# A change to a kernel

A Trainium2 kernel in raw Bass. Each change is traced through the code before it is run; then its result is given, and at the end why.

## The inputs

From the reference program:

~~~python
kernel_name = 'mk_prb_d4_jaxref_r8_d48a6e'
~~~

The reference program's inputs, by name, type and shape:

~~~text
L0_attn_x: float32 [4, 512, 128]
L0_attn_Wq: float32 [128, 128]
L0_attn_Wk: float32 [128, 128]
L0_attn_Wv: float32 [128, 128]
L0_attn_Wo: float32 [128, 128]
L0_attn_W_down_kv: float32 [128, 32]
L0_attn_W_up_k: float32 [32, 128]
L0_attn_W_up_v: float32 [32, 128]
L0_ffn_U1: float32 [128, 32]
L0_ffn_V1: float32 [32, 512]
L0_ffn_b1: float32 [512]
L0_ffn_U2: float32 [512, 32]
L0_ffn_V2: float32 [32, 128]
L0_ffn_b2: float32 [128]
L1_attn_u: float32 [128]
L1_attn_W: float32 [384, 128]
L1_attn_b: float32 [384]
L1_attn_gamma: float32 [128]
L1_attn_beta: float32 [128]
L1_ffn_w_gate: float32 [352, 128]
L1_ffn_w_up: float32 [352, 128]
L1_ffn_w_down: float32 [128, 352]
L2_attn_basis_q: float32 [32, 128]
L2_attn_phase_q: float32 [128, 32]
L2_attn_amp_q: float32 [128, 32]
L2_attn_basis_k: float32 [32, 128]
L2_attn_phase_k: float32 [128, 32]
L2_attn_amp_k: float32 [128, 32]
L2_attn_basis_v: float32 [32, 128]
L2_attn_phase_v: float32 [128, 32]
L2_attn_amp_v: float32 [128, 32]
L2_attn_basis_o: float32 [32, 128]
L2_attn_phase_o: float32 [128, 32]
L2_attn_amp_o: float32 [128, 32]
L2_ffn_router_w: float32 [128, 32]
L2_ffn_w_gate: float32 [32, 128, 96]
L2_ffn_w_up: float32 [32, 128, 96]
L2_ffn_w_down: float32 [32, 96, 128]
L2_ffn_sh_gate: float32 [128, 256]
L2_ffn_sh_up: float32 [128, 256]
L2_ffn_sh_down: float32 [256, 128]
L2_ffn_sh_gate_w: float32 [128, 1]
L3_attn_wq: float32 [128, 128]
L3_attn_bq: float32 [128]
L3_attn_wk: float32 [128, 128]
L3_attn_bk: float32 [128]
L3_attn_wv: float32 [128, 128]
L3_attn_bv: float32 [128]
L3_attn_wo: float32 [128, 128]
L3_attn_bo: float32 [128]
L3_attn_rot_cos: float32 [512, 4]
L3_attn_rot_sin: float32 [512, 4]
L3_ffn_Wg: float32 [128, 16]
L3_ffn_W1: float32 [16, 128, 256]
L3_ffn_b1: float32 [16, 256]
L3_ffn_W11: float32 [16, 128, 256]
L3_ffn_b11: float32 [16, 256]
L3_ffn_W2: float32 [16, 256, 128]
L3_ffn_b2: float32 [16, 128]
L3_ffn_Ws1: float32 [128, 512]
L3_ffn_bs1: float32 [512]
L3_ffn_Ws11: float32 [128, 512]
L3_ffn_bs11: float32 [512]
L3_ffn_Ws2: float32 [512, 128]
L3_ffn_bs2: float32 [128]
~~~

## The kernel

This version passes the check below. Parts that the changes do not touch are left out, as marked.

~~~python
import numpy as np
from contextlib import ExitStack
import concourse.bass as bass
from concourse import mybir
F32 = mybir.dt.float32
BF16 = mybir.dt.bfloat16
I32 = mybir.dt.int32
ALU = mybir.AluOpType
ACT = mybir.ActivationFunctionType
AX = mybir.AxisListType
NB, S, D = 4, 512, 128
NT = NB * S // 128
H, DH = 16, 8
C0 = 10000.0
MAGIC = 12582912.0
NEG = -3.0e38
CH2 = 26
CH3 = 36
class Queues:
    def __init__(self, nc, ctx):
        self.nc, self.ctx = nc, ctx
        self.names = ("pe", "dve", "act", "pool", "sp")
        self.sem = {n: ctx.enter_context(nc.semaphore("q_" + n)) for n in self.names}
        self.count = {n: 0 for n in self.names}
        self.todo = {n: [] for n in self.names}
        self.seen = {n: {} for n in self.names}
# ... lines 27 to 45 left out
    def _put(self, en, fn, deps, inc):
        waits = self._waits(en, deps)
        def go(e):
            for sem, val in waits:
                e.wait_ge(sem, val)
            ins = fn(e)
            if inc is not None:
                ins.then_inc(*inc)
        self.todo[en].append(go)
    def call(self, en, fn, *deps):
        self.wait_only(en, *deps)
        self.todo[en].append(fn)
    def last(self, en):
        return (en, self.sem[en], self.count[en]) if self.count[en] else None
    def op(self, en, fn, *deps):
        self.count[en] += 1
        self._put(en, fn, deps, (self.sem[en], 1))
        return (en, self.sem[en], self.count[en])
    def quiet(self, en, fn, *deps):
        self._put(en, fn, deps, None)
    def group(self, name):
        return [name, self.ctx.enter_context(self.nc.semaphore("d_" + name)), 0]
    def dma(self, en, grp, out, in_, *deps, **kw):
        grp[2] += 16
        self._put(en, lambda e: e.dma_start(out, in_, **kw), deps, (grp[1], 16))
        return (grp[0], grp[1], grp[2])
    def wait_only(self, en, *deps):
        waits = self._waits(en, deps)
        def go(e):
            for sem, val in waits:
                e.wait_ge(sem, val)
        self.todo[en].append(go)
    def run(self, block):
        @block.tensor
        def _(e):
            for f in self.todo["pe"]:
                f(e)
        @block.vector
        def _(e):
            for f in self.todo["dve"]:
                f(e)
        @block.scalar
        def _(e):
            for f in self.todo["act"]:
                f(e)
        @block.gpsimd
        def _(e):
            for f in self.todo["pool"]:
                f(e)
        @block.sync
        def _(e):
            for f in self.todo["sp"]:
                f(e)
def program(nc, T, out):
    with ExitStack() as ctx:
        build(nc, ctx, T, out)
def build(nc, ctx, T, out):
    q = Queues(nc, ctx)
    def sb(name, shape, dt=F32):
        return ctx.enter_context(nc.sbuf_tensor(name, shape, dt))
    def dve(fn, *deps, chain=True):
        return q.op("dve", fn, *deps, q.last("dve") if chain else None)
    def act(fn, *deps, chain=True):
        return q.op("act", fn, *deps, q.last("act") if chain else None)
    def pool(fn, *deps, chain=True):
        return q.op("pool", fn, *deps, q.last("pool") if chain else None)
    def pe(fn, *deps):
        return q.op("pe", fn, *deps)
    def peq(fn, *deps):
        q.quiet("pe", fn, *deps)
    def mm(o, l, r, st=True, sp=True):
        return lambda e: e.matmul(o, l, r, start=st, stop=sp)
    def copy(en, o, i, *deps, chain=True):
        if en == "act":
            return act(lambda e: e.copy(o, i), *deps, chain=chain)
        if en == "pool":
            return pool(lambda e: e.tensor_copy(o, i), *deps, chain=chain)
        return dve(lambda e: e.tensor_copy(o, i), *deps, chain=chain)
    def tt(o, a, b, op, *deps, chain=True):
        return dve(lambda e: e.tensor_tensor(o, a, b, op), *deps, chain=chain)
    def ts(o, a, s1, s2, op0, op1, *deps, chain=True):
        if op1 is None:
            return dve(lambda e: e.tensor_scalar(o, a, s1, None, op0), *deps, chain=chain)
        return dve(lambda e: e.tensor_scalar(o, a, s1, s2, op0, op1), *deps, chain=chain)
    def stt(o, a, s, b, op0, op1, *deps, chain=True):
        return dve(lambda e: e.scalar_tensor_tensor(out=o, in0=a, scalar=s, in1=b, op0=op0, op1=op1),
                   *deps, chain=chain)
    def actf(o, i, f, *deps, chain=True, **kw):
        return act(lambda e: e.activation(o, i, f, **kw), *deps, chain=chain)
    X = sb("X", [128, NT, D])
    XN = sb("XN", [128, NT, D])
    XT = sb("XT", [128, NB * S])
    YT = XN[:, :, :].rearrange("p n d -> p (n d)")
    RA = sb("RA", [128, 22528])
    RB = sb("RB", [128, 13824])
    PR = [RA[:, 12288 + 2048 * i:12288 + 2048 * i + 2048].rearrange("p (a k) -> p a k", a=4) for i in range(5)]
# ... lines 142 to 146 left out
    QK = sb("QK", [128, 2, 512])
# ... lines 148 to 153 left out
    R = sb("R", [128, 512])
# ... lines 155 to 162 left out
    rs = sb("rs", [128, NT])
    W4 = sb("W4", [128, 4, 128])
    W5 = sb("W5", [128, 3, 128])
    wsm = sb("wsm", [128, 512])
# ... lines 167 to 169 left out
    PS = ctx.enter_context(nc.psum_tensor("PS", [128, 8, 512], F32))
    bank = [PS[:, i, :] for i in range(8)]
    free = [[] for _ in range(8)]
# ... lines 173 to 202 left out
    Y = RB[:, 2048:4096].rearrange("p (u j k) -> p u j k", u=2, j=2)
# ... lines 204 to 210 left out
    d_ones = nc.dram_tensor("d_ones", (3, 4, 512), BF16, kind="Internal").ap()
    t_ones = q.dma("sp", q.group("ones"), d_ones.rearrange("c h t -> (c h t)").rearrange("(p k) -> p k", p=128), oneb[:, 0:48], t_on1)
    NT2, NT3 = 96, 48
    xd = [nc.dram_tensor(f"xd{i}", (n * 128, 128), F32, kind="Internal").ap() for i, n in enumerate((NT2, NT3))]
    yd = [nc.dram_tensor(f"yd{i}", (n * 128, 128), F32, kind="Internal").ap() for i, n in enumerate((NT2, NT3))]
# ... lines 216 to 222 left out
    def stats(src, deps):
        for n in range(NT):
            dve(lambda e, n=n: e.bn_stats(st[:, n, :], src[:, n, :]), deps, chain=False)
        t = q.last("dve")
        for n in range(NT):
            dve(lambda e, n=n: e.bn_aggr(mv[:, n, :], st[:, n, :]), t, chain=False)
        t = ts(sd[:, :], mv[:, :, 1], 1e-5, None, ALU.add, None)
        t = act(lambda e: e.sqrt(sd[:, :], sd[:, :]), t)
        return dve(lambda e: e.reciprocal(rs[:, :], sd[:, :]), t)
    def norm(src, dst, deps):
        t = stats(src, deps)
        toks = []
        for n in range(NT):
            toks.append(ts(dst[:, n, :], src[:, n, :], mv[:, n, 0:1], rs[:, n:n + 1], ALU.subtract, ALU.mult, t, chain=False))
        return toks
    def transpose4(bk, srcs, deps):
        for j, s in enumerate(srcs):
            fn = lambda e, j=j, s=s: e.transpose(bank[bk][0:s.shape[-1], j * 128:j * 128 + s.shape[0]], s, ident[0:s.shape[0], 0:s.shape[0]])
            if j == len(srcs) - 1:
                t = pe(fn, deps, free[bk], t_c)
            else:
                peq(fn, deps, free[bk], t_c)
        return t
    def to_features(src, dst, toks, more=None):
        res = []
        for i in range(4):
            bk = 4 + i
            t = transpose4(bk, [src[:, 4 * i + j, :] for j in range(4)], toks[4 * i:4 * i + 4])
            t = copy("act" if i % 2 else "dve", dst[:, 512 * i:512 * i + 512], bank[bk], t, more, chain=False)
            free[bk] = [t]
            res.append(t)
        return res
    xl = [[] for _ in range(NT)]
    def back_to_x(b, src, dep, bk):
        t = transpose4(bk, [src[:, 128 * j:128 * j + 128] for j in range(4)], [dep])
        xv = X[:, 4 * b:4 * b + 4, :].rearrange("p n d -> p (n d)")
        t2 = tt(xv, bank[bk], xv, ALU.add, t, xl[4 * b:4 * b + 4])
        free[bk] = [t2]
        for j in range(4):
            xl[4 * b + j] = [t2]
        return t, t2
    scr = [nc.dram_tensor(f"scr{i}", (128, 3, 2, 512), BF16, kind="Internal").ap() for i in range(8)]
    scr3 = [nc.dram_tensor(f"scr3{i}", (8, 3, 2, 16, 16, 32), BF16, kind="Internal").ap() for i in range(4)]
    def split_to_dram(layer, b, toks):
        g1 = q.group(f"s{layer * 4 + b}")
        en = pool if layer == 0 else dve
# ... lines 269 to 279 left out
    g_stk = [q.group(f"k{i}") for i in range(4)]
    def stack(layer, n, t_w, wait_buf):
        b, u = n // 4, n % 4
        g2 = g_stk[u]
        for c in range(9):
            for w in range(2):
# ... lines 286 to 288 left out
                else:
                    src = scr3[b][:, part, w, 4 * u:4 * u + 4, :, :].rearrange("d h g t -> d h (g t)")
                t_r = q.dma("sp", g2, stk[8 * c:8 * c + 8, u, w, :, :], src, t_w, wait_buf)
        if layer:
            t_r = q.dma("sp", g2, stk[72:75, u, 1, :, :], d_ones, t_ones, wait_buf)
        return t_r
    def spin(g):
        try:
            next(g)
            return True
        except StopIteration:
            return False
# ... lines 301 to 307 left out
        t2 = dve(lambda e: e.reciprocal(rl[:, :, :], v[:, :, :, 8]), t, st.get("rl"), chain=False)
# ... lines 309 to 312 left out
        free[7] = [t3]
# ... lines 314 to 322 left out
        free[7] = [t]
# ... lines 324 to 327 left out
    def turn():
        turns[0] = 6 - turns[0]
        return turns[0]
    def attention(layer, prep, finish, begin, rate=0.0, moe=None):
# ... lines 332 to 345 left out
        def unit(n):
            return (n // 4) % 4, n % 4
# ... lines 348 to 402 left out
        def exps0(n, u):
            pb, nb = n % 3, n % 4
            for j in range(2):
                qt = 2 * u + j
                t4 = actf(PR[pb][:, qt, :], Y[:, u, j, :], ACT.Exp, st[("y", u)], p_free[pb], chain=False, bias=nm[:, nb, qt:qt + 1])
            exp_t.setdefault(n, []).append(t4)
            y_free[u] = t4
            nm_free[(nb, u)] = t4
# ... lines 411 to 425 left out
        def stage0(n, k):
            for u in range(2):
                if n < total:
                    scores0(n, u)
                if 0 <= k < total:
                    turn0(k, u)
                if n < total:
                    exps0(n, u)
                for kt in (2 * u, 2 * u + 1):
                    value_matmuls(k, kt)
        def rowmax(n, qt):
            u, h = unit(n)
            g = n // 4
            bk = turn()
            t = pe(mm(bank[bk], stk[0:72, u, 0, h, 128 * qt:128 * qt + 128], stk[0:72, u, 1, h, :]), ready[n // 4], free[bk])
            c = 4 * (n % 4) + qt
            t = dve(lambda e: e.tensor_reduce(nmx[:, g % 3, c:c + 1], bank[bk], AX.X, ALU.max, negate=True),
                    t, nm_free.get(g % 3), chain=False)
            free[bk] = [t]
            st["nm"] = t
            if n % 4 == 3 and qt == 3:
                loading.append(maxima(g))
        def weights(n, kt):
            u, h = unit(n)
            bk = 1 + 4 * (kt % 2)
            t = pe(mm(bank[bk], stk[0:75, u, 1, h, 128 * kt:128 * kt + 128], stk[0:75, u, 0, h, :]), m_ready[n // 4], free[bk])
            t = actf(PR[n % 5][:, kt, :], bank[bk], ACT.Exp, t, slot_free[n % 5], chain=False)
            free[bk] = [t]
            evac_t.setdefault(n, []).append(t)
            st_free[n // 4] = q.last("pe")
        def stage2(n, k):
            for i in range(4):
                if n < total:
                    rowmax(n, i)
                if 0 <= k < total:
                    weights(k, i)
                value_matmuls(k, i)
                advance(rate)
        def advance(n):
            st["credit"] += n
            while st["credit"] >= 1.0:
                st["credit"] -= 1.0
                for m in moe:
                    spin(m)
        def load(b):
            old = st.get("tw")
            for x in prep(b, st):
                if st.get("tw") is not old:
                    written[b] = st["tw"]
                    while st["n"] < 16 * (b - 1) + lag:
                        yield
                yield
            written[b] = st["tw"]
            vready[b] = st["tv"]
        lag = 2 if layer == 0 else 8
        nslot = 6 if layer == 0 else 5
        slots = (lambda n: pt_slot[n % 6]) if layer == 0 else (lambda n: PR[n % 5])
        st["credit"] = 0.0
        st["n"] = 0
        for x in load(0):
            pass
        ready[0] = stack(lidx, 0, written[0], list(begin))
        yield
        for n in range(total + lag + 2):
            k = n - lag
            st["n"] = n
            if n < total:
                if n % 16 == 1 and n // 16 + 1 < 4:
                    loading.append(load(n // 16 + 1))
                u = n // 4 + 1
                if n % 4 == 0 and u < 16:
                    ready[u] = stack(lidx, u, written[u // 4], [st_free.get(u - 4), begin])
            (stage0 if layer == 0 else stage2)(n, k)
            for gs in (running, loading):
                for g in list(gs):
                    if not spin(g):
                        gs.remove(g)
        while running:
            for g in list(running):
                if not spin(g):
                    running.remove(g)
        for m in moe or ():
            while spin(m):
                pass
    tn = norm(X, XN, [t_x])
    xt = to_features(XN, XT, tn)
    t_wkv = tt(W4[:, 1, :], W4[:, 1, :], W4[:, 2, :], ALU.add, t_c)
    def bs(b):
        return slice(512 * b, 512 * b + 512)
# ... lines 515 to 518 left out
    for b in range(4):
        t = pe(mm(bank[0][0:32, :], U1, XT[:, bs(b)]), xt[b], t_w0, free[0])
        tp = copy("dve", R[0:32, :], bank[0][0:32, :], t, tprev)
        free[0] = [tp]
# ... lines 523 to 532 left out
        free[3] = [t]
        t2 = copy("dve", OT4[0:32, :], R[32:64, :], t, tprev)
# ... lines 535 to 537 left out
        free[0] = [t]
# ... lines 539 to 544 left out
        free[7] = [t1]
        yield
        t = pe(mm(bank[7], W4[:, 1, :], XT[:, bs(b)]), t_wkv, free[7])
        t2 = copy("act", R[:, :], bank[7], t, st.get("r"), tprev)
        free[7] = [t2]
# ... lines 550 to 552 left out
        t2 = copy("act", lat, bank[7][0:32, :], t, st.get("lat"))
        free[7] = [t2]
        yield
        t = pe(mm(bank[7], Wuk, lat), t2, free[7])
        t3 = copy("act", QK[:, 1, :], bank[7], t)
        free[7] = [t3]
# ... lines 559 to 565 left out
        free[7] = [tv]
# ... lines 567 to 569 left out
    def finish0(b, dep, state):
        t = pe(mm(bank[7], W4[:, 3, :], OTf[:, :]), dep, free[7])
        state["otf"] = t
        t = tt(fin[:, :], bank[7], YT[:, bs(b)], ALU.add, t, state.get("fin"))
        free[7] = [t]
        yield
        t, t2 = back_to_x(b, fin, t, 7)
        state["fin"] = t
        xdone.append(t2)
# ... lines 579 to 614 left out
    tn = norm(X, XN, [xdone])
    XM = RA[:, 16640:18688].rearrange("p (n d) -> p n d", n=16)
# ... lines 617 to 622 left out
        free[bk] = [t]
# ... lines 624 to 627 left out
    free[0] = [t_wt1]
# ... lines 629 to 632 left out
    SC = RA[:, 16400:16432].rearrange("p (u k) -> p u k", u=2)
# ... lines 634 to 688 left out
        free[0] = [t]
# ... lines 690 to 692 left out
    free[0] = [t_wq]
# ... lines 694 to 721 left out
        free[6] = [t]
        back_to_x(b, fin, t, 7)
    x1 = q.last("dve")
    pe1, act1, dve1 = q.last("pe"), q.last("act"), q.last("dve")
# ... lines 726 to 736 left out
    rw = wsm[:, 0:33]
# ... lines 738 to 747 left out
        t_w2a = q.dma("sp", g_w2a, am[:, 32 * i:32 * i + 32], T["L2_attn_amp_" + n])
    tn = norm(X, XN, [x1])
    xt = to_features(XN, XT, tn)
    TWO_PI = 2.0 * np.pi
# ... lines 752 to 770 left out
    t_wt2 = copy("dve", woT2[:, :], bank[0][0:32, 128:256], tp)
    tp = transpose4(1, [bas[0:96, 0, :], bas[0:32, 1, :]], [t_w2a])
    copy("dve", baT2[:, 0:96], bank[1][:, 0:96], tp)
    t_wt2 = copy("dve", baT2[:, 96:128], bank[1][:, 128:160], tp)
    free[0] = free[1] = [t_wt2]
    t_wt2b = q.last("pe")
    resT = R[0:96, :]
    def prep2(b, st):
        buf, w_v = b % 2, st.get(("v", b % 2))
        t = pe(mm(bank[7][0:96, :], baT2[:, 0:96], XT[:, bs(b)]), xt[b], t_wt2, free[7])
        t0 = copy("act", resT[:, :], bank[7][0:96, :], t, st.get("res"))
        free[7] = [t0]
        yield
        t = pe(mm(bank[7], wT2[0:32, :], resT[0:32, :]), t0, free[7])
        t1 = act(lambda e: e.mul(QK[:, 0, :], bank[7], DH ** -0.5), t, st.get("qk"))
        free[7] = [t1]
        yield
        t = pe(mm(bank[7], wT2[32:64, :], resT[32:64, :]), free[7])
        t3 = copy("act", QK[:, 1, :], bank[7], t)
        free[7] = [t3]
        tq, st["tw"] = split_to_dram(1, b, [t1, t3, st.get("parts")])
        st["qk"], st["parts"] = tq, st["tw"]
        yield
        for j in range(4):
            t = pe(mm(bank[7][:, 128 * j:128 * j + 128], resT[64:96, 128 * j:128 * j + 128], wT2[64:96, :]), free[7])
        st["res"] = t
        tv = copy("dve", V9[:, buf, :, :, 0:8], bank[7].rearrange("p (a h d) -> p a h d", a=4, d=8), t, w_v)
        free[7] = [tv]
        st["tv"] = tv
    x2 = []
    def finish2(b, dep, state):
        t = pe(mm(bank[7][0:32, :], baT2[:, 96:128], OTf[:, :]), dep, free[7])
        state["otf"] = t
        t = copy("dve", lat, bank[7][0:32, :], t, state.get("lat"))
        free[7] = [t]
        yield
        t = pe(mm(bank[7], woT2[:, :], lat), t, free[7])
        state["lat"] = t
        t = copy("act", fin[:, :], bank[7], t, state.get("fin"))
        free[7] = [t]
        yield
        t, t2 = back_to_x(b, fin, t, 7)
        state["fin"] = t
        x2.append(t2)
    begin2, beside2 = [pe1, act1, dve1], []
    att2 = attention(2, prep2, finish2, begin2, 2.2, beside2)
    next(att2)
    IDX = RA[:, 8192:8256].bitcast(I32).rearrange("p (n j) -> p n j", j=4)
    WJ = RA[:, 8256:8320].rearrange("p (n j) -> p n j", j=4)
    TE = RA[0:1, 8320:8416].bitcast(I32)
    SG = RA[:, 8416:8432]
    XG = RA[:, 8448:9216].rearrange("p (u t k) -> p u t k", u=3, t=2)
    XGT = RA[:, 9216:9472].rearrange("p (u k) -> p u k", u=2)
    HB = RA[:, 9472:9984].rearrange("p (u k) -> p u k", u=2)
    HT = RA[:, 9984:10496].rearrange("p (u c k) -> p u c k", u=2, c=2)
    YO = RA[:, 10496:10880].rearrange("p (u k) -> p u k", u=3)
    BI = RA[0:54, 10880:11136].bitcast(BF16)
    SELB = RA[0:54, 11136:12288].bitcast(BF16)
    LG = RA[:, 12288:14336]
    RT = RA[0:33, 14336:14848]
    VS = RA[:, 14848:15360]
    EQ = RA[:, 15360:15872]
    MB = RA[:, 15872:16128].bitcast(BF16)
    MC = RA[:, 16128:16416].bitcast(BF16)
    CN = RA[:, 16416:16544].rearrange("p (u e) -> p u e", u=4)
    CM = RA[0:1, 16640:19712]
    V8 = RA[:, 19712:19840].rearrange("p (n e) -> p n e", n=16)
    def routing(ne, k, w, ncol, ntile, wdeps, xt, prior, extra):
        L = LG[:, 0:16 * 40].rearrange("p (n e) -> p n e", n=16)
        E = LG[:, 640:640 + 16 * 36].rearrange("p (n e) -> p n e", n=16)
        M = LG[:, 1280:1280 + 16 * 40].rearrange("p (n e) -> p n e", n=16)
        M8 = LG[:, 1920:2048].rearrange("p (n e) -> p n e", n=16)
        ex = 8 - k
        for n in range(16):
            t = pe(mm(bank[2][:, 33 * (n % 8):33 * (n % 8) + ncol], XT[:, 128 * n:128 * n + 128], w), wdeps, xt, free[2])
            if n % 8 == 7:
                t = copy("dve", L[:, n - 7:n + 1, 0:ncol], bank[2][:, 0:264].rearrange("p (n e) -> p n e", n=8)[:, :, 0:ncol], t, prior)
                free[2] = [t]
        if ncol > ne:
            t = actf(E[:, :, ne], L[:, :, ne], ACT.Sigmoid, t)
            ts(SG[:, :], E[:, :, ne], 0.5, None, ALU.mult, None, t)
# ... lines 852 to 858 left out
        tt(M[:, :, 0:ne], L[:, :, 0:ne], M[:, :, 0:ne], ALU.not_equal)
        t = tt(L[:, :, 0:ne], L[:, :, 0:ne], mxv.broadcast_to([128, 16, ne]), ALU.subtract)
        t_e = actf(E[:, :, 0:ne], L[:, :, 0:ne], ACT.Exp, t)
        m3 = M[:, :, 0:ne]
# ... lines 863 to 867 left out
        for n in range(16):
            t = tt(mc[:, ne * (n + 1):ne * (n + 2)], mc[:, ne * n:ne * (n + 1)], mb[:, ne * n:ne * (n + 1)], ALU.add)
        pe(mm(bank[2][:, 0:16 * ne], trib[:, :], mb, True, False), t, t_tri, free[2])
        t_r = pe(mm(bank[2][:, 0:16 * ne], oneb[:, :], mc[:, 0:16 * ne], False, True), t_on1)
        t = pe(mm(bank[3][:, 0:ne], oneb[:, :], mc[:, 16 * ne:17 * ne]), free[3])
        til, inc, bas_, on_ = [CN[:, i, 0:ne] for i in range(4)]
        t = ts(til, bank[3][:, 0:ne], 1.0 / 128.0, 0.49609375, ALU.mult, ALU.add, t)
        free[3] = [t]
        ts(til, til, MAGIC, None, ALU.add, None)
        ts(til, til, MAGIC, None, ALU.subtract, None)
        dve(lambda e: e.memset(on_, 1.0))
        dve(lambda e: e.tensor_tensor_scan(inc, on_, til, 0.0, ALU.mult, ALU.add))
        tt(bas_, inc, til, ALU.subtract)
        ts(bas_, bas_, 128.0, 1.0, ALU.mult, ALU.add)
        vs = VS[:, 0:16 * ne].rearrange("p (n e) -> p n e", e=ne)
        t = tt(vs, bank[2][:, 0:16 * ne].rearrange("p (n e) -> p n e", e=ne), bas_.unsqueeze(1).broadcast_to([128, 16, ne]), ALU.add, t_r)
        free[2] = [t]
        t = tt(vs, vs, m3, ALU.mult)
        for n in range(16):
            dve(lambda e, n=n: e.max(V8[:, n, :], vs[:, n, :]), t, chain=False)
        ts(EQ[:, 0:16 * k].rearrange("p (n j) -> p n j", j=k), V8[:, :, 0:k], -1.0, None, ALU.add, None)
        t_ix = copy("dve", IDX[:, :, 0:k], EQ[:, 0:16 * k].rearrange("p (n j) -> p n j", j=k))
        cm = CM[:, 0:ntile * ne].rearrange("p (i e) -> p i e", e=ne)
        tt(cm, irow[0:1, 0:ntile].unsqueeze(2).broadcast_to([1, ntile, ne]), inc[0:1, :].unsqueeze(1).broadcast_to([1, ntile, ne]), ALU.is_ge)
        dve(lambda e: e.tensor_reduce(EQ[0:1, 0:ntile], cm, AX.X, ALU.add))
        ts(EQ[0:1, 0:ntile], EQ[0:1, 0:ntile], float(ne - 1), None, ALU.min, None)
        t_te = copy("dve", TE[:, 0:ntile], EQ[0:1, 0:ntile])
        ev = E[:, :, 0:ne]
        tt(ev, ev, m3, ALU.mult, t_e)
        dve(lambda e: e.tensor_reduce(sd[:, :], ev, AX.X, ALU.add))
        dve(lambda e: e.reciprocal(rs[:, :], sd[:, :]))
        t_w = tt(ev, ev, rs[:, :].unsqueeze(2).broadcast_to([128, 16, ne]), ALU.mult)
        eq = EQ[:, 0:16 * ne].rearrange("p (n e) -> p n e", e=ne)
        for j in range(k):
            tt(eq, vs, V8[:, :, j:j + 1].broadcast_to([128, 16, ne]), ALU.is_equal)
            tt(eq, eq, ev, ALU.mult)
            dve(lambda e, j=j: e.tensor_reduce(WJ[:, :, j], eq, AX.X, ALU.add))
        t = ts(WJ[:, :, 0:k], WJ[:, :, 0:k], 0.5, None, ALU.mult, None)
        if extra is not None:
            for i in range(4):
                t2 = transpose4(2 + i % 2, [E[:, 4 * i + j, 0:ne] for j in range(4)], [t_w])
                t2 = copy("act", RT[0:ne, :], bank[2 + i % 2][0:ne, :], t2, q.last("pe"))
                free[2 + i % 2] = [t2]
                for j in range(4):
                    n = 4 * i + j
                    peq(mm(bank[4][:, 128 * j:128 * j + 128], RT[0:ne, 128 * j:128 * j + 128], extra[0], True, False), t2, free[4])
                    t3 = pe(mm(bank[4][:, 128 * j:128 * j + 128], extra[1], extra[2], False, True), extra[3])
                xv = X[:, 4 * i:4 * i + 4, :].rearrange("p n d -> p (n d)")
                t3 = tt(xv, bank[4], xv, ALU.add, t3, xl[4 * i:4 * i + 4])
                free[4] = [t3]
                for j in range(4):
                    xl[4 * i + j] = [t3]
        return [t_ix, t_te, t]
    beg3 = [pe1, act1, dve1, t_wt2, t_wt2b]
    g_w3a = q.group("w3a")
    for i, n in enumerate("qkvo"):
        q.dma("sp", g_w3a, W4[:, i, :], T["L3_attn_w" + n], beg3)
    brow = row1[:, 0:512]
    for i, n in enumerate("qkv"):
        q.dma("sp", g_w3a, brow[:, 128 * i:128 * i + 128], T["L3_attn_b" + n].rearrange("(p c) -> p c", p=1))
    wg3 = wsm[:, 64:80]
    q.dma("sp", g_w3a, wg3, T["L3_ffn_Wg"], beg3)
    BFt = RA[0:18, 19840:20352]
    BPt = RA[0:18, 20352:21120].bitcast(BF16).rearrange("p (c k) -> p c k", c=3)
    SLt = RA[0:54, 21120:22272]
    g_b3 = q.group("b3")
    for c, n in enumerate(("1", "11")):
        q.dma("sp", g_b3, BFt[0:16, 256 * c:256 * c + 256], T["L3_ffn_b" + n], beg3)
        q.dma("sp", g_b3, BFt[16:18, 256 * c:256 * c + 256], T["L3_ffn_bs" + n].rearrange("(s i) -> s i", s=2), beg3)
    t_sl = None
    for i in range(2):
        t = q.dma("sp", g_b3, SLt, T["k_sel3"][:, 1152 * i:1152 * i + 1152], beg3, t_sl)
        t_sl = pool(lambda e, i=i: e.tensor_copy(SELB[:, 1152 * i:1152 * i + 1152], SLt[:, :]), t)
    t_b3 = t
    t = pool(lambda e: e.tensor_copy(BPt[:, 0, :], BFt[:, :]), t_b3)
    t = pool(lambda e: e.tensor_tensor(BFt[:, :], BFt[:, :], BPt[:, 0, :], ALU.subtract), t)
    t = pool(lambda e: e.tensor_copy(BPt[:, 1, :], BFt[:, :]), t)
    t = pool(lambda e: e.tensor_tensor(BPt[:, 2, :], BFt[:, :], BPt[:, 1, :], ALU.subtract), t)
    d_b3 = nc.dram_tensor("d_b3", (3, 18, 512), BF16, kind="Internal").ap()
    g_b3b = q.group("b3b")
    t = q.dma("sp", g_b3b, d_b3.rearrange("c e k -> e c k"), BPt[:, :, :], t)
    t_b3 = q.dma("sp", g_b3b, BI, d_b3.rearrange("c e k -> (c e) k"), t)
    b2w = W5[0:16, 2, :]
    q.dma("sp", g_w3a, b2w, T["L3_ffn_b2"], beg3)
    bo_, bs2_ = wsm[0:1, 96:224], wsm[0:1, 224:352]
    q.dma("sp", g_w3a, bo_, T["L3_attn_bo"].rearrange("(p c) -> p c", p=1))
    q.dma("sp", g_w3a, bs2_, T["L3_ffn_bs2"].rearrange("(p c) -> p c", p=1))
    rc, rsn = bsm[:, 20:24], bsm[:, 24:28]
    q.dma("sp", g_w3a, rc, T["L3_attn_rot_cos"][511:512, :].broadcast_to([128, 4]))
    t_w3a = q.dma("sp", g_w3a, rsn, T["L3_attn_rot_sin"][511:512, :].broadcast_to([128, 4]))
    g_sc = q.group("sc")
    g_xg = [q.group(f"xg{i}") for i in range(3)]
    g_yo = [q.group(f"yo{i}") for i in range(3)]
    g_ga = [q.group(f"ga{i}") for i in range(6)]
    def scatter(d, n, j, *deps):
        g_sc[2] += 16
        q._put("pool", lambda e: e.indirect_dma_start(d, bass.IndirectOffsetOnAxis(ap=IDX[:, n, j:j + 1], axis=0), XN[:, n, :], None),
               deps, (g_sc[1], 16))
        return (g_sc[0], g_sc[1], g_sc[2])
    def gather(g, o, d, n, j, *deps):
        g[2] += 16
        q._put("pool", lambda e: e.indirect_dma_start(o, None, d, bass.IndirectOffsetOnAxis(ap=IDX[:, n, j:j + 1], axis=0)),
               deps, (g[1], 16))
        return (g[0], g[1], g[2])
    def experts(lx, k, ntile, nexp, ff, dn0, shared, gate, bias, t_r, deps, after, slow):
        t_ix, t_te, t_wj = t_r
        nsh = len(shared)
        items = shared + list(range(ntile))
        xg_free, xgt_free, hb_free, ht_free, yo_free = [None] * 3, [None] * 2, [None] * 2, [None] * 2, [None] * 3
        xg_t, xgt_t, hb_t, vals = {}, {}, {}, {}
        sc = [(n, j) for n in range(16) for j in range(k)]
        t_sc = [None]
        stores = []
        def rows(r):
            if r < ntile:
                u = r // 2 % 3
                xg_t[r] = xg_t[r + 1] = q.dma("sp", g_xg[u], XG[:, u, :, :], xd[lx][128 * r:128 * r + 256, :].rearrange("(t p) d -> p t d", p=128), t_sc[0], xg_free[u])
        def turned(i):
            if i >= len(items) or i < nsh:
                return
            r = i - nsh
            u = r // 2 % 3
            def offsets(e):
                v = nc.values_load(TE[0:1, r:r + 1], engines=[mybir.EngineType.PE], min_val=0, max_val=nexp - 1,
                                   skip_runtime_bounds_check_because="a count of experts, cut to the last one on the chip")
                vals[i] = (e.snap(v * (2 * ff)), e.snap(v * (128 * ((ff + 127) // 128)) + dn0), e.snap(v * 128) if bias is not None else None)
            q.call("pe", offsets, t_te)
            t = pe(lambda e: e.transpose(bank[2][:, 0:128], XG[:, u, r % 2, :], ident[:, :]), xg_t[r], free[2])
# ... lines 996 to 998 left out
        def hidden(i):
            if i >= len(items):
                return
            bk = 3 + i % 2
            if i < nsh:
                n, wgu, f, be = items[i][0], items[i][1], items[i][2], items[i][4]
                lhs = XT[:, 128 * n:128 * n + 128]
                t = pe(mm(bank[bk][:, 0:2 * f], lhs, wgu, True, bias is None), deps, free[bk])
                if bias is not None:
                    t = pe(mm(bank[bk][:, 0:2 * f], SELB[:, 128 * be:128 * be + 128], BI[:, :], False, True))
            else:
                f = ff
                lhs = XGT[:, i % 2, :]
                t = pe(lambda e: e.matmul(bank[bk][:, 0:2 * f], lhs, RB[:, bass.ds(vals[i][0], 2 * f)], start=True, stop=bias is None),
                       deps, xgt_t[i], free[bk])
                if bias is not None:
                    t = pe(lambda e: e.matmul(bank[bk][:, 0:2 * f], SELB[:, bass.ds(vals[i][2], 128)], BI[:, :], start=False, stop=True))
                xgt_free[i % 2] = t
            h = HB[:, i % 2, 0:f]
            hb_t[i] = [t, actf(h, bank[bk][:, 0:f], ACT.Tanh, t, hb_free[i % 2], chain=False, scale=0.5)]
        def gated(i):
            if i >= len(items):
                return
            bk = 3 + i % 2
            f = items[i][2] if i < nsh else ff
            h = HB[:, i % 2, 0:f]
            t = hb_t[i]
            t2 = stt(h, h, 1.0, bank[bk][:, 0:f], ALU.add, ALU.mult, t, chain=False)
            t2 = tt(h, h, bank[bk][:, f:2 * f], ALU.mult, t2, chain=False)
            free[bk] = [t[1], t2]
            hb_t[i] = t2
        def hturned(i):
            f = items[i][2] if i < nsh else ff
            m = min(f, 128)
            for c in range(0, f, 128):
                fn = lambda e, c=c: e.transpose(bank[2][0:m, c:c + 128], HB[:, i % 2, c:c + m], ident[:, :])
                t = pe(fn, hb_t[i], free[2])
            hb_free[i % 2] = t
            nc_ = (f + 127) // 128
            t = copy("act", HT[0:m, i % 2, 0:nc_, :], bank[2][0:m, 0:128 * nc_].rearrange("p (c k) -> p c k", k=128), t, ht_free[i % 2], chain=False)
            free[2] = [t]
            hb_t[i] = t
        def down(i):
            f = items[i][2] if i < nsh else ff
            m = min(f, 128)
            nc_ = (f + 127) // 128
            for c in range(nc_):
                if i < nsh:
                    fn = mm(bank[3 + i % 2][:, 0:128], HT[0:m, i % 2, c, :], items[i][3][c], c == 0, c == nc_ - 1)
                else:
                    def fn(e, c=c):
                        return e.matmul(bank[3 + i % 2][:, 0:128], HT[0:m, i % 2, c, :], RB[0:m, bass.ds(vals[i][1] + 128 * c, 128)], start=c == 0, stop=c == nc_ - 1)
                t = pe(fn, hb_t[i], free[3 + i % 2])
            ht_free[i % 2] = t
            if i < nsh:
                n = items[i][0]
                t = stt(X[:, n, :], bank[3 + i % 2][:, 0:128], gate(n), X[:, n, :], ALU.mult, ALU.add, t, xl[n], chain=False)
                xl[n] = [t]
            else:
                r = i - nsh
                t = copy("dve", YO[:, i % 3, :], bank[3 + i % 2][:, 0:128], t, yo_free[i % 3], chain=False)
                yo_free[i % 3] = q.dma("sp", g_yo[i % 3], yd[lx][128 * r:128 * r + 128, :], YO[:, i % 3, :], t)
            free[3 + i % 2] = [t]
        hidden(0)
        yield
        gated(0)
        yield
        for i in range(len(items)):
            left = nsh - 5 - i
            for _ in range(-(-len(sc) // left) if left > 0 else len(sc)):
                t_sc[0] = scatter(xd[lx], *sc.pop(0), t_ix, t_zero, deps)
            r = i - nsh + 4
            if r >= 0 and r % 2 == 0:
                rows(r)
            hturned(i)
            yield
            for _ in range(slow if i < nsh - 4 else 0):
                yield
            hidden(i + 1)
            yield
            gated(i + 1)
            turned(i + 2)
            yield
            down(i)
            yield
        after(q.last("pe"))
        bufs = [XG[:, i, 0, :] for i in range(3)] + [YO[:, i, :] for i in range(3)]
        buf_free = [[xg_free, yo_free]] * 6
        n_ = 0
        for n in range(16):
            for j in range(k):
                u = n_ % 6
                t = gather(g_ga[u], bufs[u], yd[lx], n, j, buf_free[u])
                t = stt(X[:, n, :], bufs[u], WJ[:, n, j:j + 1], X[:, n, :], ALU.mult, ALU.add, t, t_wj, xl[n], chain=False)
                xl[n] = [t]
                buf_free[u] = t
                n_ += 1
                yield
    w3gu = RB[:, 0:9216].rearrange("p (e i) -> p e i", e=18)
    w3d = RB[:, 9216:13824].rearrange("p (c k) -> p c k", k=128)
    g_w3 = q.group("w3")
    w3_t = []
    def load_w3(t):
        for i, (n, shn) in enumerate((("W1", "Ws1"), ("W11", "Ws11"))):
            q.dma("sp", g_w3, w3gu[:, 16:18, 256 * i:256 * i + 256], T["L3_ffn_" + shn].rearrange("h (s i) -> h s i", s=2), t)
            q.dma("sp", g_w3, w3gu[:, 0:16, 256 * i:256 * i + 256], T["L3_ffn_" + n].rearrange("e h i -> h e i"), t)
        q.dma("sp", g_w3, w3d[:, 32:36, :], T["L3_ffn_Ws2"].rearrange("(c p) h -> p c h", p=128), t)
        w3_t.append(q.dma("sp", g_w3, w3d[:, 0:32, :], T["L3_ffn_W2"].rearrange("e i h -> (e i) h").rearrange("(c p) h -> p c h", p=128), t))
    for n in range(16):
        xl[n] = [tn[n]]
    t_r = routing(32, 4, rw, 33, NT2, [t_w2a], xt, [pe1], None)
    shared2 = [(n, s2gu, 256, [s2d[:, c, :] for c in range(2)], None) for n in range(16)]
    moe2 = experts(0, 4, NT2, 32, 96, 6656, shared2, lambda n: SG[:, n:n + 1], None, t_r, [t_w2, xt, tn], lambda t: load_w3(t), 3)
    begin2.extend(q.last(n) for n in ("pe", "dve", "act", "pool"))
    beside2.append(moe2)
    for _ in att2:
        pass
    pe2 = q.last("pe")
    pe2b, act2b, dve2b = q.last("pe"), q.last("act"), q.last("dve")
    tn = norm(X, XN, [xl])
    xt = to_features(XN, XT, tn)
    wT3 = wT[:, 256:512].rearrange("p (c k) -> p c k", c=2)
    wr3 = wT[:, 0:256].rearrange("p (c k) -> p c k", c=2)
    rtm = RA[:, 22272:22528]
    br3 = row1[:, 512:768]
    ones = R[0:1, :]
    t_on = pool(lambda e: e.memset(ones, 1.0), pe2b)
    tp = transpose4(0, [W4[:, i, :] for i in range(4)], [t_w3a])
    copy("dve", fin[:, 0:256], bank[0][:, 0:256], tp)
    t = copy("dve", wT[:, 256:512], bank[0][:, 256:512], tp)
    free[0] = [t]
    def rope(dst, src, np_):
        s4 = src.rearrange("p (g j r) -> p g j r", j=4, r=2)
        d4 = dst.rearrange("p (g j r) -> p g j r", j=4, r=2)
        t4 = rtm[0:np_, 0:128].rearrange("p (g j) -> p g j", j=4)
        cb = rc[0:np_, :].unsqueeze(1).broadcast_to([np_, 32, 4])
        sb_ = rsn[0:np_, :].unsqueeze(1).broadcast_to([np_, 32, 4])
        re, im = s4[:, :, :, 0], s4[:, :, :, 1]
        tt(t4, im, sb_, ALU.mult)
        tt(d4[:, :, :, 0], re, cb, ALU.mult)
        tt(d4[:, :, :, 0], d4[:, :, :, 0], t4, ALU.subtract)
        tt(t4, im, cb, ALU.mult)
        tt(d4[:, :, :, 1], re, sb_, ALU.mult)
        return tt(d4[:, :, :, 1], d4[:, :, :, 1], t4, ALU.add)
    rope(wT[:, 0:256], fin[:, 0:256], 128)
    t_wr = rope(br3, brow[:, 0:256], 1)
    t_bs = tt(bo_, bo_, bs2_, ALU.add)
    def prep3(b, st):
        buf, w_v = b % 2, st.get(("v", b % 2))
        t1 = None
        for w in range(2):
            peq(mm(bank[7], wr3[:, w, :], XT[:, bs(b)], True, False), xt[b], t_wr, t_on, free[7])
            t = pe(mm(bank[7], br3[:, 128 * w:128 * w + 128], ones[:, :], False, True))
            sc = 1.0 / float(np.float32(np.sqrt(8))) if w == 0 else 1.0
            t1 = act(lambda e, w=w, sc=sc: e.mul(QK[:, w, :], bank[7], sc), t, st.get("qk"))
            free[7] = [t1]
            yield
        tq, st["tw"] = split_to_dram(2, b, [t1, st.get("parts")])
        st["qk"], st["parts"] = tq, st["tw"]
        yield
        for j in range(4):
            peq(mm(bank[7][:, 128 * j:128 * j + 128], XT[:, 512 * b + 128 * j:512 * b + 128 * j + 128], wT3[:, 0, :], True, False), free[7])
            t = pe(mm(bank[7][:, 128 * j:128 * j + 128], ones[:, 0:128], brow[:, 256:384], False, True))
        v7 = bank[7].rearrange("p (a k g d) -> p a k g d", a=4, k=4, g=4)
        vo = V9[:, buf, :, :, :].rearrange("p k (a r) s -> p a k r s", r=4)
        first = True
        for r in range(4):
            for g in range(4):
                tv = copy("dve" if r % 2 else "act", vo[32 * g:32 * g + 32, :, :, r, 0:8], v7[32 * r:32 * r + 32, :, :, g, :], t, w_v, chain=False)
        free[7] = [q.last("dve"), q.last("act")]
        st["tv"] = [q.last("dve"), q.last("act")]
    x3 = []
    def finish3(b, dep, state):
        t = pe(mm(bank[7], wT3[:, 1, :], OTf[:, :]), dep, free[7])
        state["otf"] = t
        t = copy("act", fin[:, :], bank[7], t, state.get("fin"))
        free[7] = [t]
        yield
        t, t2 = back_to_x(b, fin, t, 7)
        state["fin"] = t
        x3.append(t2)
    begin3, beside3 = [pe2b, act2b, dve2b], []
    att3 = attention(3, prep3, finish3, begin3, 1.6, beside3)
    next(att3)
    for n in range(16):
        xl[n] = [tn[n]]
    t_r = routing(16, 2, wg3, 16, NT3, [t_w3a], xt, [pe2b, t_sl], (b2w, ones[:, 0:128], bo_, [t_on, t_bs]))
    shared3 = [(n, w3gu[:, 16 + s_, :], 256, [w3d[:, 32 + 2 * s_ + c, :] for c in range(2)], 16 + s_) for n in range(16) for s_ in range(2)]
    moe3 = experts(1, 2, NT3, 16, 256, 9216, shared3, lambda n: 0.5, True, t_r, [w3_t, t_b3, t_sl, xt, tn], lambda t: None, 0)
    begin3.extend(q.last(n) for n in ("pe", "dve", "act", "pool"))
    beside3.append(moe3)
    for _ in att3:
        pass
    return store(q, nc, ctx, out, X, [xl])
def store(q, nc, ctx, out, X, deps):
    g = q.group("out")
    t = q.dma("sp", g, out.rearrange("b s d -> (b s) d").rearrange("(n p) d -> p n d", p=128), X[:, :, :], deps)
    q.wait_only("sp", t)
    block = ctx.enter_context(nc.Block())
    q.run(block)
_INS = ['L0_attn_x', 'L0_attn_Wq', 'L0_attn_Wk', 'L0_attn_Wv', 'L0_attn_Wo', 'L0_attn_W_down_kv', 'L0_attn_W_up_k',
# ... lines 1200 to 1204 left out
        'L2_ffn_sh_up', 'L2_ffn_sh_down', 'L2_ffn_sh_gate_w', 'L3_attn_wq', 'L3_attn_bq', 'L3_attn_wk', 'L3_attn_bk',
        'L3_attn_wv', 'L3_attn_bv', 'L3_attn_wo', 'L3_attn_bo', 'L3_attn_rot_cos', 'L3_attn_rot_sin', 'L3_ffn_Wg',
        'L3_ffn_W1', 'L3_ffn_b1', 'L3_ffn_W11', 'L3_ffn_b11', 'L3_ffn_W2', 'L3_ffn_b2', 'L3_ffn_Ws1', 'L3_ffn_bs1',
        'L3_ffn_Ws11', 'L3_ffn_bs11', 'L3_ffn_Ws2', 'L3_ffn_bs2']
def constants():
    i = np.arange(S, dtype=np.float32)
    decay = np.exp(np.float32(-0.01 * 0.01) * np.abs(i[:, None] - i[None, :])).astype(np.float32)
    sel3 = (np.arange(18 * 128)[None, :] // 128 == np.arange(54)[:, None] % 18).astype(np.float32)
    tri = np.triu(np.ones((128, 128), np.float32), 1)
    iota = np.arange(96, dtype=np.float32)[None, :]
    return {"k_ident": np.eye(128, dtype=np.float32), "k_decay": decay, "k_tri": tri, "k_iota": iota, "k_sel3": sel3}
def kernel(**inputs):
    import numpy as _np
# ... lines 1218 to 1222 left out
    for name in _INS:
        a = _np.ascontiguousarray(inputs[name])
        arrays[f"in_{name}"] = a
        args[name] = nc.dram_tensor(f"in_{name}", a.shape, _mybir.dt.from_np(a.dtype), kind="ExternalInput").ap()
    for name, a in constants().items():
        arrays[name] = a
        args[name] = nc.dram_tensor(name, a.shape, _mybir.dt.from_np(a.dtype), kind="ExternalInput").ap()
    o = nc.dram_tensor("out_0", (NB, S, D), _mybir.dt.float32, kind="ExternalOutput").ap()
# ... lines 1231 to 1234 left out
~~~

## The check

Each version is built for the chip and then run in the instruction-level simulator with its race detector on. The run must end, and the outputs must be finite and agree with the reference within bounds. A version can fail by a data race, a semaphore race, a deadlock, NaN or inf, wrong values, a read of memory that it has not written, or a refusal by the build. The simulator fills memory that was never written with NaN and refuses most reads of bytes that still belong to an earlier tile. The race detector takes semaphore waits and drains, with what follows from them, as order. Queue order serves between TensorE's matmuls and transposes, except in the row-tile case below; on another engine it does not order a compute instruction's write after an earlier compute instruction's read, whatever the distance. It also counts as data races, when nothing orders them, two engines on one PSUM bank and 32-partition quadrant, reads included; two matmuls from different row tiles of one tiling mode into one bank and quadrant; and two Pool instructions in which different Q7 cores both read or both write the same 16 partitions, the cores being counted from each operand's start partition. A wait on an engine's compute instruction covers its earlier compute instructions. Most reads of SBUF or PSUM bytes last written under another tensor's name are refused, padding included.

## Change 1, to the kernel above

~~~diff
--- before.py
+++ after.py
@@ -477,7 +477,7 @@
                 yield
             written[b] = st["tw"]
             vready[b] = st["tv"]
-        lag = 2 if layer == 0 else 8
+        lag = 2 if layer == 0 else 6
         nslot = 6 if layer == 0 else 5
         slots = (lambda n: pt_slot[n % 6]) if layer == 0 else (lambda n: PR[n % 5])
         st["credit"] = 0.0
@@ -813,7 +813,7 @@
         state["fin"] = t
         x2.append(t2)
     begin2, beside2 = [pe1, act1, dve1], []
-    att2 = attention(2, prep2, finish2, begin2, 2.2, beside2)
+    att2 = attention(2, prep2, finish2, begin2, 2.44, beside2)
     next(att2)
     IDX = RA[:, 8192:8256].bitcast(I32).rearrange("p (n j) -> p n j", j=4)
     WJ = RA[:, 8256:8320].rearrange("p (n j) -> p n j", j=4)
@@ -827,7 +827,6 @@
     BI = RA[0:54, 10880:11136].bitcast(BF16)
     SELB = RA[0:54, 11136:12288].bitcast(BF16)
     LG = RA[:, 12288:14336]
-    RT = RA[0:33, 14336:14848]
     VS = RA[:, 14848:15360]
     EQ = RA[:, 15360:15872]
     MB = RA[:, 15872:16128].bitcast(BF16)
@@ -835,7 +834,7 @@
     CN = RA[:, 16416:16544].rearrange("p (u e) -> p u e", u=4)
     CM = RA[0:1, 16640:19712]
     V8 = RA[:, 19712:19840].rearrange("p (n e) -> p n e", n=16)
-    def routing(ne, k, w, ncol, ntile, wdeps, xt, prior, extra):
+    def routing(ne, k, w, ncol, ntile, wdeps, xt, prior):
         L = LG[:, 0:16 * 40].rearrange("p (n e) -> p n e", n=16)
         E = LG[:, 640:640 + 16 * 36].rearrange("p (n e) -> p n e", n=16)
         M = LG[:, 1280:1280 + 16 * 40].rearrange("p (n e) -> p n e", n=16)
@@ -896,27 +895,13 @@
         tt(ev, ev, m3, ALU.mult, t_e)
         dve(lambda e: e.tensor_reduce(sd[:, :], ev, AX.X, ALU.add))
         dve(lambda e: e.reciprocal(rs[:, :], sd[:, :]))
-        t_w = tt(ev, ev, rs[:, :].unsqueeze(2).broadcast_to([128, 16, ne]), ALU.mult)
+        tt(ev, ev, rs[:, :].unsqueeze(2).broadcast_to([128, 16, ne]), ALU.mult)
         eq = EQ[:, 0:16 * ne].rearrange("p (n e) -> p n e", e=ne)
         for j in range(k):
             tt(eq, vs, V8[:, :, j:j + 1].broadcast_to([128, 16, ne]), ALU.is_equal)
             tt(eq, eq, ev, ALU.mult)
             dve(lambda e, j=j: e.tensor_reduce(WJ[:, :, j], eq, AX.X, ALU.add))
         t = ts(WJ[:, :, 0:k], WJ[:, :, 0:k], 0.5, None, ALU.mult, None)
-        if extra is not None:
-            for i in range(4):
-                t2 = transpose4(2 + i % 2, [E[:, 4 * i + j, 0:ne] for j in range(4)], [t_w])
-                t2 = copy("act", RT[0:ne, :], bank[2 + i % 2][0:ne, :], t2, q.last("pe"))
-                free[2 + i % 2] = [t2]
-                for j in range(4):
-                    n = 4 * i + j
-                    peq(mm(bank[4][:, 128 * j:128 * j + 128], RT[0:ne, 128 * j:128 * j + 128], extra[0], True, False), t2, free[4])
-                    t3 = pe(mm(bank[4][:, 128 * j:128 * j + 128], extra[1], extra[2], False, True), extra[3])
-                xv = X[:, 4 * i:4 * i + 4, :].rearrange("p n d -> p (n d)")
-                t3 = tt(xv, bank[4], xv, ALU.add, t3, xl[4 * i:4 * i + 4])
-                free[4] = [t3]
-                for j in range(4):
-                    xl[4 * i + j] = [t3]
         return [t_ix, t_te, t]
     beg3 = [pe1, act1, dve1, t_wt2, t_wt2b]
     g_w3a = q.group("w3a")
@@ -929,29 +914,40 @@
     q.dma("sp", g_w3a, wg3, T["L3_ffn_Wg"], beg3)
     BFt = RA[0:18, 19840:20352]
     BPt = RA[0:18, 20352:21120].bitcast(BF16).rearrange("p (c k) -> p c k", c=3)
-    SLt = RA[0:54, 21120:22272]
+    SLt = RA[0:54, 21120:21888]
     g_b3 = q.group("b3")
     for c, n in enumerate(("1", "11")):
         q.dma("sp", g_b3, BFt[0:16, 256 * c:256 * c + 256], T["L3_ffn_b" + n], beg3)
         q.dma("sp", g_b3, BFt[16:18, 256 * c:256 * c + 256], T["L3_ffn_bs" + n].rearrange("(s i) -> s i", s=2), beg3)
     t_sl = None
-    for i in range(2):
-        t = q.dma("sp", g_b3, SLt, T["k_sel3"][:, 1152 * i:1152 * i + 1152], beg3, t_sl)
-        t_sl = pool(lambda e, i=i: e.tensor_copy(SELB[:, 1152 * i:1152 * i + 1152], SLt[:, :]), t)
+    for i in range(3):
+        t = q.dma("sp", g_b3, SLt, T["k_sel3"][:, 768 * i:768 * i + 768], beg3, t_sl)
+        t_sl = pool(lambda e, i=i: e.tensor_copy(SELB[:, 768 * i:768 * i + 768], SLt[:, :]), t)
     t_b3 = t
     t = pool(lambda e: e.tensor_copy(BPt[:, 0, :], BFt[:, :]), t_b3)
     t = pool(lambda e: e.tensor_tensor(BFt[:, :], BFt[:, :], BPt[:, 0, :], ALU.subtract), t)
     t = pool(lambda e: e.tensor_copy(BPt[:, 1, :], BFt[:, :]), t)
     t = pool(lambda e: e.tensor_tensor(BPt[:, 2, :], BFt[:, :], BPt[:, 1, :], ALU.subtract), t)
+    B2 = W5[0:54, 2, 0:64].bitcast(BF16)
+    g_bu = q.group("bu")
+    BFu = RA[0:18, 22272:22400]
+    BPu = RA[0:18, 21888:22080].bitcast(BF16).rearrange("p (c k) -> p c k", c=3)
+    q.dma("sp", g_bu, BFu[0:16, :], T["L3_ffn_b2"], beg3)
+    q.dma("sp", g_bu, BFu[16:17, :], T["L3_ffn_bs2"].rearrange("(p c) -> p c", p=1), beg3)
+    t_b2 = q.dma("sp", g_bu, BFu[17:18, :], T["L3_attn_bo"].rearrange("(p c) -> p c", p=1), beg3)
+    t2 = pool(lambda e: e.tensor_tensor(BFu, BFu, BFu, ALU.add), t_b2)
+    t2 = pool(lambda e: e.tensor_copy(BPu[:, 0, :], BFu), t2)
+    t2 = pool(lambda e: e.tensor_tensor(BFu, BFu, BPu[:, 0, :], ALU.subtract), t2)
+    t2 = pool(lambda e: e.tensor_copy(BPu[:, 1, :], BFu), t2)
+    t2 = pool(lambda e: e.tensor_tensor(BPu[:, 2, :], BFu, BPu[:, 1, :], ALU.subtract), t2)
+    d_b2 = nc.dram_tensor("d_b2", (3, 18, 128), BF16, kind="Internal").ap()
+    g_b2 = q.group("b2")
+    t2 = q.dma("sp", g_b2, d_b2.rearrange("c e k -> e c k"), BPu, t2)
+    t_b2 = q.dma("sp", g_b2, B2, d_b2.rearrange("c e k -> (c e) k"), t2, beg3)
     d_b3 = nc.dram_tensor("d_b3", (3, 18, 512), BF16, kind="Internal").ap()
     g_b3b = q.group("b3b")
     t = q.dma("sp", g_b3b, d_b3.rearrange("c e k -> e c k"), BPt[:, :, :], t)
     t_b3 = q.dma("sp", g_b3b, BI, d_b3.rearrange("c e k -> (c e) k"), t)
-    b2w = W5[0:16, 2, :]
-    q.dma("sp", g_w3a, b2w, T["L3_ffn_b2"], beg3)
-    bo_, bs2_ = wsm[0:1, 96:224], wsm[0:1, 224:352]
-    q.dma("sp", g_w3a, bo_, T["L3_attn_bo"].rearrange("(p c) -> p c", p=1))
-    q.dma("sp", g_w3a, bs2_, T["L3_ffn_bs2"].rearrange("(p c) -> p c", p=1))
     rc, rsn = bsm[:, 20:24], bsm[:, 24:28]
     q.dma("sp", g_w3a, rc, T["L3_attn_rot_cos"][511:512, :].broadcast_to([128, 4]))
     t_w3a = q.dma("sp", g_w3a, rsn, T["L3_attn_rot_sin"][511:512, :].broadcast_to([128, 4]))
@@ -1042,12 +1038,20 @@
             f = items[i][2] if i < nsh else ff
             m = min(f, 128)
             nc_ = (f + 127) // 128
+            o = bank[3 + i % 2][:, 0:128]
+            if bias is not None:
+                if i < nsh:
+                    fn = mm(o, SELB[:, 128 * items[i][4]:128 * items[i][4] + 128], B2, True, False)
+                else:
+                    fn = lambda e: e.matmul(o, SELB[:, bass.ds(vals[i][2], 128)], B2, start=True, stop=False)
+                peq(fn, free[3 + i % 2])
             for c in range(nc_):
+                first = c == 0 and bias is None
                 if i < nsh:
-                    fn = mm(bank[3 + i % 2][:, 0:128], HT[0:m, i % 2, c, :], items[i][3][c], c == 0, c == nc_ - 1)
+                    fn = mm(o, HT[0:m, i % 2, c, :], items[i][3][c], first, c == nc_ - 1)
                 else:
-                    def fn(e, c=c):
-                        return e.matmul(bank[3 + i % 2][:, 0:128], HT[0:m, i % 2, c, :], RB[0:m, bass.ds(vals[i][1] + 128 * c, 128)], start=c == 0, stop=c == nc_ - 1)
+                    def fn(e, c=c, first=first):
+                        return e.matmul(o, HT[0:m, i % 2, c, :], RB[0:m, bass.ds(vals[i][1] + 128 * c, 128)], start=first, stop=c == nc_ - 1)
                 t = pe(fn, hb_t[i], free[3 + i % 2])
             ht_free[i % 2] = t
             if i < nsh:
@@ -1084,16 +1088,19 @@
         after(q.last("pe"))
         bufs = [XG[:, i, 0, :] for i in range(3)] + [YO[:, i, :] for i in range(3)]
         buf_free = [[xg_free, yo_free]] * 6
-        n_ = 0
-        for n in range(16):
-            for j in range(k):
-                u = n_ % 6
-                t = gather(g_ga[u], bufs[u], yd[lx], n, j, buf_free[u])
-                t = stt(X[:, n, :], bufs[u], WJ[:, n, j:j + 1], X[:, n, :], ALU.mult, ALU.add, t, t_wj, xl[n], chain=False)
+        pairs = [(n, j) for n in range(16) for j in range(k)]
+        got = []
+        for i in range(len(pairs) + 6):
+            if i >= 6:
+                n, j = pairs[i - 6]
+                u = i % 6
+                t = stt(X[:, n, :], bufs[u], WJ[:, n, j:j + 1], X[:, n, :], ALU.mult, ALU.add, got[i - 6], t_wj, xl[n], chain=False)
                 xl[n] = [t]
                 buf_free[u] = t
-                n_ += 1
-                yield
+            if i < len(pairs):
+                got.append(gather(g_ga[i % 6], bufs[i % 6], yd[lx], *pairs[i], buf_free[i % 6]))
+            yield
+            yield
     w3gu = RB[:, 0:9216].rearrange("p (e i) -> p e i", e=18)
     w3d = RB[:, 9216:13824].rearrange("p (c k) -> p c k", k=128)
     g_w3 = q.group("w3")
@@ -1106,7 +1113,7 @@
         w3_t.append(q.dma("sp", g_w3, w3d[:, 0:32, :], T["L3_ffn_W2"].rearrange("e i h -> (e i) h").rearrange("(c p) h -> p c h", p=128), t))
     for n in range(16):
         xl[n] = [tn[n]]
-    t_r = routing(32, 4, rw, 33, NT2, [t_w2a], xt, [pe1], None)
+    t_r = routing(32, 4, rw, 33, NT2, [t_w2a], xt, [pe1])
     shared2 = [(n, s2gu, 256, [s2d[:, c, :] for c in range(2)], None) for n in range(16)]
     moe2 = experts(0, 4, NT2, 32, 96, 6656, shared2, lambda n: SG[:, n:n + 1], None, t_r, [t_w2, xt, tn], lambda t: load_w3(t), 3)
     begin2.extend(q.last(n) for n in ("pe", "dve", "act", "pool"))
@@ -1142,7 +1149,6 @@
         return tt(d4[:, :, :, 1], d4[:, :, :, 1], t4, ALU.add)
     rope(wT[:, 0:256], fin[:, 0:256], 128)
     t_wr = rope(br3, brow[:, 0:256], 1)
-    t_bs = tt(bo_, bo_, bs2_, ALU.add)
     def prep3(b, st):
         buf, w_v = b % 2, st.get(("v", b % 2))
         t1 = None
@@ -1178,13 +1184,13 @@
         state["fin"] = t
         x3.append(t2)
     begin3, beside3 = [pe2b, act2b, dve2b], []
-    att3 = attention(3, prep3, finish3, begin3, 1.6, beside3)
+    att3 = attention(3, prep3, finish3, begin3, 1.5, beside3)
     next(att3)
     for n in range(16):
         xl[n] = [tn[n]]
-    t_r = routing(16, 2, wg3, 16, NT3, [t_w3a], xt, [pe2b, t_sl], (b2w, ones[:, 0:128], bo_, [t_on, t_bs]))
+    t_r = routing(16, 2, wg3, 16, NT3, [t_w3a], xt, [pe2b, t_sl])
     shared3 = [(n, w3gu[:, 16 + s_, :], 256, [w3d[:, 32 + 2 * s_ + c, :] for c in range(2)], 16 + s_) for n in range(16) for s_ in range(2)]
-    moe3 = experts(1, 2, NT3, 16, 256, 9216, shared3, lambda n: 0.5, True, t_r, [w3_t, t_b3, t_sl, xt, tn], lambda t: None, 0)
+    moe3 = experts(1, 2, NT3, 16, 256, 9216, shared3, lambda n: 0.5, True, t_r, [w3_t, t_b3, t_b2, t_sl, xt, tn], lambda t: None, 0)
     begin3.extend(q.last(n) for n in ("pe", "dve", "act", "pool"))
     beside3.append(moe3)
     for _ in att3:
~~~

### Trace

1. The diff, in order.
- `lag` goes from 8 to 6 for layers 2 and 3; the `att2` rate from 2.2 to 2.44.
- `RT` and the `extra` block of `routing` go (banks 2, 3, 4, updates of X and `xl`).
- `SLt` shrinks to RA 21120:21888 and the selector is copied in three pieces.
- New: `BFu` (RA 22272:22400), `BPu` (RA 21888:22080), `B2` (W5 rows 0:54, plane 2), `d_b2`, groups `bu` and `b2`. `b2w`, `bo_`, `bs2_`, `t_bs` go.
- `down` starts its group with a bias matmul in bank 3 or 4.
- The gather loop keeps six gathers in flight.
- `att3` rate 1.5; `t_b2` joins the `moe3` deps.

2. Does `lag` 6 break the score groups? `rowmax` of group g ends in trip 4g+3, and `loading.append(maxima(g))` gives it spins in trips 4g+3, 4g+4 and 4g+5; `weights(4g)` reads `m_ready[g]` in trip 4g+6. Before, there were five spins. `maxima` is left out, so its number of yields is not visible; three steps look enough for a reduction, a store and a load, but this stays a remainder.

3. Is a `stk` slot overwritten early? For n=16, u=5, the wait is `st_free.get(1)`; its last weights are k=7, in trip 13, before trip 16. With lag 8 it was trip 15. Smaller lag only gives more margin. Closed by `st_free[n // 4] = q.last("pe")`.

4. V9 for block b: `while st["n"] < 16 * (b - 1) + lag`. For b=2 the load starts at n=17; prep2's third spin (n=19) sets `tw`, it then yields until 22, yields once more, and writes V in trip 23, where k=17. With lag 8 it was trip 25, k=17 too. The position relative to k is unchanged, and the copy waits on `t`, a matmul queued on PE after the value matmuls of that point. `written[b]` is set at n=19, before stack needs it at n=28.

5. PR slots cover RA 12288:22528, which holds the routing scratch and the new `BFu`/`BPu`. Can `weights` now write there while Pool or a DMA still reads? PR[4] is 20480:22528, first written at k=4 (n=10). The stack for u=1 is issued on SP at n=0 of the loop, after `begin2.extend(...)` put Pool's last instruction into `begin`; `rowmax(4)` on PE waits for it at n=4, and weights start at n=6, later in the PE queue. So every Pool read precedes even the PR[3] write over `BFt`. The DMA that reads `BPu` is awaited on SP by the next one: `t_b2 = q.dma("sp", g_b2, B2, ..., t2, beg3)`. That wait precedes the stack. Ordered.

6. `BFu` overlaps `rtm`, whose `t4` is 22272:22400 exactly. `rope` runs on DVE after attention 2, and DVE has by then waited on PE instructions that follow the stacks, which followed Pool's last. The overlap is real but ordered.

7. First writes of `BFu`: rows 0:16, 16:17 and 17:18 by three DMAs of group `bu`, wait at 48, all three counted. All 18 rows are written before `tensor_tensor(BFu, BFu, BFu, ALU.add)`. They wait on `beg3`, as `SLt` did; earlier users of 22272:22400 in layers 0 and 1 are partly left out. `BPu` is 192 words = 3×128 bf16, and planes 0, 1, 2 are all written. Pool operations chain by `q.last("pool")`, so the cores of rows 0:15 and 16:17 are never in flight on two of them at once. All operands are in SBUF, as the Trainium skill's PSUM page requires of GpSimd.

8. Selector: 3×768 = 2304 = 18×128, and `SELB` is 1152 words = 2304 bf16. Each DMA into `SLt` waits on the previous copy. Group `b3`: waits at 80, 96, 112, each reached only with everything issued so far complete. `t_b3 = t` stays the last of them. Pool's later ops use `t2`, so `t` still names the last `BPt` op when `d_b3` is stored.

9. SP against Pool, for a cycle: SP issues the `bu` loads, then waits on Pool's `t2`; Pool waits only on DMAs placed earlier on SP. No cycle.

10. `B2` is read by `peq(fn, free[3 + i % 2])`, which names no load. PE has earlier waited on `deps` in `hidden(0)`, and `t_b2` is in those deps for `moe3`. It is written under W5's own name, rows 0:54, 64 words = 128 bf16, matching the 54 selector rows.

11. Values: the selector column for expert e picks rows e, e+18, e+36, the three bf16 parts of 2·b2[e]. The hidden value carries a factor 2 and `WJ` a factor 0.5, so w·b2 results. Shared items with 16 give 2·bs2 × 0.5; with 17, 2·bo × 0.5. Each token tile has one item of each, so bs2 + bo is added once, replacing the removed `extra` path.

12. Accumulation: bias matmul start=True, then c=0 with `first` False and the last with stop. The skill's PSUM page says `first_mm` clears the whole bank's bits; does another group stand open there? `hidden(i+1)` is in the other bank, and bank 3+i%2 was released by `free[bk] = [t[1], t2]` in `gated`, which the bias matmul waits for. Nothing is queued between bias and c=0. For layer 2, `first = c == 0`. `vals[i][2]` is snapped in `turned`, before both uses; it only lives as long as `vals[i][1]` did.

13. Removed block: `t_on` still guards `ones` in `prep3`; `xl[n] = [tn[n]]` stands. E is last read by DVE, and weights follow through DVE maxima. Bank 3 is freed by `free[3] = [t]`, bank 4 by `to_features`.

14. Gather, k=4: 64 pairs, 70 trips. i=0: gather into slot 0 after `xg_free`, `yo_free`. i=6: stt takes `got[0]`, pair 0, slot 0, sets `buf_free[0]`, then gather 6 waits on it. i=69: stt takes pair 63, slot 3, equal to 63%6. Each slot has its own semaphore, so one increment is in flight per group. `yo_free` holds the latest store of each group, hence all yd stores. X order is kept by `xl[n]`; the drain `while spin(m)` takes the extra yields.

15. Weighing: no fault shows. The riskiest access is the PR write by `weights` at the shorter lag over `BFu`/`BPu`, closed by stack's wait on `begin` ahead of `rowmax(4)`. The unseen yields of `maxima` and earlier users of RA 22272:22400 remain. The forecast is a pass.

Verdict before the run: it passes the check (chance of passing: 80 in 100).

### Result

The version passed the check.

## Why change 1 passed

A near version failed with a data race:

~~~text
RaceCondition: Single-core race (core 0)
WRITE(RA) without proper synchronization with prior op READ(RA) which is DVE instruction #2445, but this WRITE is only synchronized with DVE instructions through #2358.
Prior Instruction I-14699 : DVE TensorReduce wait:S[q_dve]>=2188 out=[dt.float32@RA_set+15360:[[22528, 1], [1, 96]]] in=[dt.float32@RA_set+16640:[[22528, 1], [32, 96], [1, 32]]] op=AluOpType.add axis=AxisListType.X  update:S[q_dve]++1
Current Instruction I-23114 :  PL TensorCopy wait:S[q_pool]>=32 out=[dt.bfloat16@RA_set+38912:[[45056, 18], [1, 128]]] in=[dt.float32@RA_set+22272:[[22528, 18], [1, 128]]]  update:S[q_pool]++1
~~~

From that version to this one:

~~~diff
--- before.py
+++ after.py
@@ -915,5 +915,5 @@
     BFt = RA[0:18, 19840:20352]
     BPt = RA[0:18, 20352:21120].bitcast(BF16).rearrange("p (c k) -> p c k", c=3)
-    SLt = RA[0:54, 21120:22272]
+    SLt = RA[0:54, 21120:21888]
     g_b3 = q.group("b3")
     for c, n in enumerate(("1", "11")):
@@ -921,7 +921,7 @@
         q.dma("sp", g_b3, BFt[16:18, 256 * c:256 * c + 256], T["L3_ffn_bs" + n].rearrange("(s i) -> s i", s=2), beg3)
     t_sl = None
-    for i in range(2):
-        t = q.dma("sp", g_b3, SLt, T["k_sel3"][:, 1152 * i:1152 * i + 1152], beg3, t_sl)
-        t_sl = pool(lambda e, i=i: e.tensor_copy(SELB[:, 1152 * i:1152 * i + 1152], SLt[:, :]), t)
+    for i in range(3):
+        t = q.dma("sp", g_b3, SLt, T["k_sel3"][:, 768 * i:768 * i + 768], beg3, t_sl)
+        t_sl = pool(lambda e, i=i: e.tensor_copy(SELB[:, 768 * i:768 * i + 768], SLt[:, :]), t)
     t_b3 = t
     t = pool(lambda e: e.tensor_copy(BPt[:, 0, :], BFt[:, :]), t_b3)
@@ -932,5 +932,5 @@
     g_bu = q.group("bu")
     BFu = RA[0:18, 22272:22400]
-    BPu = RA[0:18, 19456:19648].bitcast(BF16).rearrange("p (c k) -> p c k", c=3)
+    BPu = RA[0:18, 21888:22080].bitcast(BF16).rearrange("p (c k) -> p c k", c=3)
     q.dma("sp", g_bu, BFu[0:16, :], T["L3_ffn_b2"], beg3)
     q.dma("sp", g_bu, BFu[16:17, :], T["L3_ffn_bs2"].rearrange("(p c) -> p c", p=1), beg3)
~~~

The change could most easily have broken on where the new scratch lies in RA. Layer 2's `routing` runs on DVE with nothing ordering it against the Pool work that prepares layer 3's biases; only disjoint words keep them apart. `CM = RA[0:1, 16640:19712]` is filled completely: 96 tiles × 32 experts = 3072 words.

The near version had `BPu` at 19456:19648, inside `CM` on partition 0. The message names the pair: the DVE `TensorReduce` reading RA+16640 as [32, 96], [1, 32], and the Pool `TensorCopy` writing bf16 offset 38912 (word 19456) from 22272. That is `e.tensor_copy(BPu[:, 0, :], BFu)`. Pool's waits reached DVE only through #2358, while the read is #2445.

`BPu = RA[0:18, 21888:22080]` keeps it right. Room came from shrinking `SLt` to 768 words, 21120:21888, with the selector loaded in three pieces; at 1152 words `SLt` ended at 22272 and covered that place. The routing names printed end with `V8` at 19840. The deciding rule is the check's: a write and another access to the same words on two engines race when no semaphore wait or drain, with what follows from them, orders them. The addresses come from the code and the message.

The trace in hindsight. The forecast was right. What decided it were steps 5, 10, 12 and 14: the `begin` wait, the `t_b2` dependency, the accumulation flags and the six gather slots, all of which recount correctly. The place where the near version broke was not tested: step 7 counts `BPu` as 192 words and looks at earlier users of `BFu`, but no step sets `BPu` against `CM`, `V8` or the other `routing` scratch that runs beside it. Step 2 rests on the left-out `maxima`, step 7 on left-out layers 0 and 1. The pass settles both doubts for the simulator; the chip is not run.

To carry over. When a change places new scratch by hand in a shared buffer, compare its word range with every region that an unordered engine uses meanwhile, at that region's full extent for the largest call (here 96 × 32 words of `CM`), not only with later reuse.
